# Path signatures, a lambda attention layer, and a routed expert layer

A Trainium2 kernel in raw Bass, and a series of changes to it. Each change is traced through the code, then its result is given.

`signatures` handles 32 tiles of 126 tokens in a loop skewed over several tiles: GpSimd and VectorE form outer products, TensorE turns them into sums in PSUM, ScalarE and VectorE take those out, and the sync engine stores the results to DRAM. `middle` walks 16 groups of four batch items through lambda attention, normalises and gates each token, and lets GpSimd scatter token rows into `routed`, which was filled beforehand with rows marked `NOBODY`. `experts` loads 39 blocks of 128 rows from `routed` into a ring of eight `XS` buffers and runs the expert layers on them. Every engine has its own instruction stream, and counting semaphores carry the ordering between engines, including which engine may next touch a PSUM bank.

## The inputs

The reference program's inputs, by name, type and shape:

~~~text
x: float32 [64, 64, 7]
L0_tok_W: float32 [128, 4680]
L0_tok_b: float32 [128]
L0_attn_Wq: float32 [128, 128]
L0_attn_bq: float32 [128]
L0_attn_Wk: float32 [128, 16]
L0_attn_bk: float32 [16]
L0_attn_Wv: float32 [128, 16]
L0_attn_bv: float32 [16]
L0_attn_gq: float32 [128]
L0_attn_betaq: float32 [128]
L0_attn_gv: float32 [16]
L0_attn_betav: float32 [16]
L0_attn_Wpos: float32 [16, 1, 3, 3]
L0_attn_Wout: float32 [128, 128]
L0_attn_bout: float32 [128]
L0_ffn_gate_w: float32 [8, 128]
L0_ffn_w1: float32 [8, 512, 128]
L0_ffn_w2: float32 [8, 128, 512]
L0_ffn_w3: float32 [8, 512, 128]
L0_ffn_sw1: float32 [512, 128]
L0_ffn_sw2: float32 [128, 512]
~~~

## The kernel

This version passes the check below. Parts that the changes do not touch are left out, as marked.

~~~python
import concourse.bass as bass
from concourse import mybir
from contextlib import ExitStack
import numpy as np
f32 = mybir.dt.float32
f32r = mybir.dt.float32r
i32 = mybir.dt.int32
u32 = mybir.dt.uint32
ALU = mybir.AluOpType
ACT = mybir.ActivationFunctionType
AX = mybir.AxisListType
NB, S, F = 64, 63, 128
C = 8
NT, TOK = 32, 126
N = NB * S
DK, NH = 16, 8
QKV = F + 2 * DK
C3, C2 = C ** 3, C ** 2
TAIL = C2 + C + 1
NCH = C3 // 128
EPS = 1e-5
SP = 64
VB = 18 * SP + SP
HALF = DK // 2 * SP
GB = 4
NG = NB // GB
E, I = 8, 512
SLOTS = 39
IDC, HC, ROW = F, F + 4, 2 * F + 4
REGION = 4096
FILL, FILLS = 9, 30
NOBODY = 1 << 20
RB = 6
K_ID, K_LX, K_LI, K_LR, K_ONE, K_MB, K_REV, K_IO = 0, 128, 254, 380, 506, 634, 642, 650
K_CV = K_IO + SLOTS
K_BD = K_CV + 2
K_RUN = K_BD + 3 * 8 + NH + 3 * 8
K_NE = K_RUN + E
K_END = K_NE + E
P_GQ, P_BETAQ, P_BQ, P_GV, P_BETAV, P_BV = range(6)
class Links:
    def __init__(self, eng, sem):
        self.eng, self.sem, self.base, self.n = eng, sem, 0, 0
# ... lines 44 to 46 left out
    def wait(self):
        self.eng.wait_ge(self.sem, self.base + self.n)
# ... lines 49 to 59 left out
def on(k, low, high):
    return not isinstance(k, int) or low <= k < high
def hold_waits(eng, turn):
    eng.nop().then_inc(turn, 1)
def wait_from_one(eng, sem, value):
    if not isinstance(value, int) or value > 0:
        eng.wait_ge(sem, value)
def build(nc, path_now, path_next, path_first, wsig, consts, token_ids, tok_b, qkv_b, bout_b, vecs, wqkv, wpos, wout,
          gate_w, sw1, sw2, w13, w2, out):
    q_raw = nc.dram_tensor("q_raw", [N, F], f32, kind="Internal").ap()
    k_raw = nc.dram_tensor("k_raw", [N, DK], f32, kind="Internal").ap()
    v_raw = nc.dram_tensor("v_raw", [N, DK], f32, kind="Internal").ap()
    v_pad = nc.dram_tensor("v_pad", [2, NB, VB], f32, kind="Internal").ap()
    pat_q = nc.dram_tensor("pat_q", [2, S, F], f32, kind="Internal").ap()
    h_rows = nc.dram_tensor("h_rows", [N, ROW - IDC], f32, kind="Internal").ap()
    routed = nc.dram_tensor("routed", [FILL * FILLS * 128, ROW], f32, kind="Internal").ap()
    out_rows = out.rearrange("b s f -> (b s) f")
    with ExitStack() as whole:
        def keep(name, shape, dt=f32):
            return whole.enter_context(nc.sbuf_tensor(name, shape, dt))
        K = keep("K", [128, K_END])
        ident, ident_t = K[:, K_ID:K_ID + 128], K[0:TOK, K_ID:K_ID + TOK]
        before, upto_now = K[0:TOK, K_LX:K_LX + TOK], K[0:TOK, K_LI:K_LI + TOK]
        PV = keep("PV", [128, 6])
# ... lines 84 to 88 left out
        WP, WO, GW = keep("WP", [100, 128]), keep("WO", [128, F]), keep("GW", [F, E])
        W1h, W1l = (keep(n, [F, E, 2 * I], f32r) for n in ("W1h", "W1l"))
        OF, RO = keep("OF", [1, SLOTS], i32), keep("RO", [1, SLOTS], i32)
        PS = [whole.enter_context(nc.psum_tensor(f"PS{n}", [128, 512], f32)) for n in range(8)]
        early_in = whole.enter_context(nc.semaphore("early_in"))
# ... lines 94 to 97 left out
def signatures(nc, m):
# ... lines 99 to 104 left out
    with ExitStack() as ctx:
        def sb(name, shape, dt=f32):
            return ctx.enter_context(nc.sbuf_tensor(name, shape, dt))
        def sem(name):
            return ctx.enter_context(nc.semaphore(name))
# ... lines 110 to 113 left out
        INC, TOP = (sb(n, [TOK, 2, C3]) for n in ("INC", "TOP"))
        AXs = sb("AXs", [TOK, 2, TAIL])
        AS = sb("AS", [128, NCH, TOK])
        Ah, Al = (sb(n, [128, 2, NCH + 1, TOK], f32r) for n in ("Ah", "Al"))
        WR = sb("WR", [128, 2, 2, 512])
        Wh, Wl = (sb(n, [128, NCH + 1, 2, 512], f32r) for n in ("Wh", "Wl"))
        Vt = sb("Vt", [TOK, 2, C])
        Z = sb("Z", [TOK, 2, F])
# ... lines 122 to 124 left out
        ST, MV, SD = sb("ST", [TOK, 2, 6]), sb("MV", [TOK, 2, 2]), sb("SD", [TOK, 2, 2])
        XN = sb("XN", [TOK, 2, F])
        XT = sb("XT", [128, 2, TOK])
        QS = sb("QS", [TOK, 2, QKV])
        H, HB, boutb = sb("H", [TOK, 2, F]), sb("HB", [TOK, 2, F]), sb("boutb", [TOK, F])
        spare = W1l[:].bitcast(f32)
        STG = spare[:, E - NCH + 1:E].rearrange("p c (h n) -> p c h n", h=2)
        SR1, SR2 = spare[:, NCH, 0:I], spare[:, NCH, I:2 * I].rearrange("p (i f) -> p i f", f=F)
        WRW = sb("WRW", [F, 2, I])
        nobody = sb("nobody", [128, ROW])
        psA = PS[0][:, 0:NCH * TOK].rearrange("p (c s) -> p c s", c=NCH)
        psT = PS[1][:, 0:NCH * TOK].rearrange("p (c s) -> p c s", c=NCH)
        psB = PS[6][0:TAIL, F:F + TOK]
        psU = [[PS[2 + 2 * u + h][0:TOK, :].rearrange("p (d o) -> p d o", d=4) for h in range(2)] for u in range(2)]
        psH = PS[6][0:TOK, 0:F]
        psX = PS[7][:, 0:TOK]
# ... lines 141 to 160 left out
        BY_POOL = 2
        psS = [PS[n][0:TOK, :] for n in (7, 4, 5, 7)]
        def outer(eng, o, a, b, ts):
            n = ts.stop - ts.start
            return eng.tensor_tensor(o[:, ts], a[:, ts].unsqueeze(3).broadcast_to([TOK, n, C, C]),
                                     b[:, ts].unsqueeze(2).broadcast_to([TOK, n, C, C]), ALU.mult)
        def run_steps(eng, step, after={}, extra=None, first=2):
            for k in range(-1, 4):
                step(k, k % 2)
                if k in after:
                    after[k]()
            for k in range(4, 2 * first):
                step(k, k % 2)
            if extra:
                with eng.Fori(first, first + E) as j:
                    for u in range(2):
                        step(j * 2 + u, u)
                        extra(j, u)
                first += E
            with eng.Fori(first, 15) as j:
                for u in range(2):
                    step(j * 2 + u, u)
            for k in range(30, NT + 2):
                step(k, k % 2)
        @block.sync
        def _(sp):
# ... lines 187 to 194 left out
            for to, src in ((WP[:], wpos), (GW[:], gate_w), (WO[:], wout), (SR1, sw1), (SR2, sw2)):
                sp.dma_start(to, src).then_inc(early_in, 16)
            sp.dma_start(h_rows[:, 0:HC - IDC], token_ids).then_inc(ids_set, 16)
            sp.wait_ge(nobody_set, 2)
            def step(k, u):
                if on(k - 2, 0, NT):
                    t = k - 2
                    sp.wait_ge(qs_ready, t + 1)
                    sp.dma_start(q_raw[bass.ds(t * TOK, TOK), :], QS[:, u, 0:F]).then_inc(qs_stored[u], 16)
                    sp.dma_start(k_raw[bass.ds(t * TOK, TOK), :], QS[:, u, F:F + DK]).then_inc(qs_stored[u], 16)
                    sp.dma_start(v_raw[bass.ds(t * TOK, TOK), :], QS[:, u, F + DK:QKV]).then_inc(qs_stored[u], 16)
                    sp.wait_ge(hb_ready, t + 1)
                    sp.dma_start(h_rows[bass.ds(t * TOK, TOK), HC - IDC:ROW - IDC], HB[:, u]).then_inc(h_stored[u], 16)
                    if on(k - 2, 0, FILLS):
                        sp.dma_start(routed[bass.ds(t * FILL * 128, FILL * 128), :].rearrange("(t p) c -> p t c", p=128),
                                     nobody[:].unsqueeze(1).broadcast_to([128, FILL, ROW])).then_inc(routed_set, 16)
            def load_w1(j, u):
                n = (j - 2) * 2 + u
                sp.wait_ge(w1_lo, n + 1)
                sp.dma_start(WRW[:, u], w13[:, bass.ds(j - 2, 1), I * u:I * u + I].rearrange("p e i -> p (e i)")).then_inc(w1_in[u], 16)
            run_steps(sp, step, extra=load_w1)
            for u in range(2):
                sp.wait_ge(qs_stored[u], 48 * NT // 2)
                sp.wait_ge(h_stored[u], 16 * NT // 2)
            sp.wait_ge(routed_set, 16 * FILLS)
            sp.wait_ge(ids_set, 16)
        @block.gpsimd
        def _(pool):
            pool.memset(A2X[:, :, C2 + C:TAIL], 1.0).then_inc(consts_set, 1)
            pool.memset(eps[:], EPS).then_inc(consts_set, 1)
            pool.memset(nobody[:], 0.0).then_inc(nobody_set, 1)
            pool.wait_ge(nobody_set, 1)
            pool.memset(nobody[:, IDC:IDC + 1].bitcast(i32), NOBODY).then_inc(nobody_set, 1)
            pool.sem_inc(w1_lo, 2)
            def second_horner(ts):
                outer(pool, A2T, C4h, Vthird, ts).then_inc(a2t_ready, 1)
# ... lines 231 to 236 left out
            def others():
                second_horner(slice(8, NT))
            def sums_ready():
                pool.wait_ge(a2_ready, 4)
                pool.wait_ge(w_lo_dve, NCH + 1 - BY_POOL)
                pool.wait_ge(small_in, 80)
                pool.wait_ge(s_hi, 2)
                pool.tensor_tensor(S1l[:], SR1, S1h[:].bitcast(f32), ALU.subtract).then_inc(s_lo, 1)
                pool.tensor_tensor(S2[:, :, 1], SR2, S2[:, :, 0].bitcast(f32), ALU.subtract).then_inc(s_lo, 1)
            def step(k, u):
                if on(k - 1, 0, NT):
                    pool.wait_ge(h_ready, k)
                    if isinstance(k, int):
                        if k >= 3:
                            pool.wait_ge(h_stored[1 - u], 16 * ((k - 1) // 2))
                    else:
                        pool.wait_ge(h_stored[1 - u], freed[u])
                    pool.tensor_tensor(HB[:, 1 - u], H[:, 1 - u], boutb[:], ALU.add).then_inc(hb_ready, 1)
                t = k + 1
                if on(t, 0, NT):
                    wait_from_one(pool, at_done, t - 1)
                    pool.tensor_tensor(
                        TOP[:, 1 - u].rearrange("p (a b) -> p a b", b=C),
                        A2T[:, bass.ds(t, 1)].rearrange("p t a b -> p (t a b)").unsqueeze(2).broadcast_to([TOK, C2, C]),
                        Vhalf[:, bass.ds(t, 1)].broadcast_to([TOK, C2, C]), ALU.mult).then_inc(top_ready, 1)
            def w1_low(j, u):
                pool.wait_ge(w1_hi, (j - 3) * 2 + u + 1)
# ... lines 264 to 285 left out
        def _(act):
            for c in range(NCH + 1):
                act.wait_ge(wsig_in[c], 16)
                act.activation(Wh[:, c], raw[c], ACT.Copy).then_inc(w_hi, 1)
            act.wait_ge(a2_ready, 2)
            act.wait_ge(a2x_ready, 1)
            act.wait_ge(consts_set, 2)
            def step(k, u):
                if on(k + 1, 0, NT):
                    wait_from_one(act, at_done, k)
                    act.activation(AXs[:, 1 - u], A2X[:, bass.ds(k + 1, 1)].rearrange("p t c -> p (t c)"), ACT.Copy).then_inc(ax_ready, 1)
                if on(k + 1, 0, NT):
                    act.wait_ge(tt_done, k + 2)
                    wait_from_one(act, al_ready, k + 1)
                    act.activation(AS[:], psT, ACT.Copy).then_inc(tt_ready, 1)
                if on(k - 1, 0, NT):
                    act.wait_ge(mv_ready, k)
                    act.activation(SD[:, 1 - u, 0:1], MV[:, 1 - u, 1:2], ACT.Sqrt, bias=eps[0:TOK, :]).then_inc(sd_ready, 1)
                if on(k + 1, 0, NT):
                    act.wait_ge(at_done, k + 2)
                    wait_from_one(act, u1_done, k)
                    act.activation(Ah[0:TAIL, 1 - u, NCH], psB, ACT.Copy).then_inc(ah_ready, 1)
                    act.wait_ge(as_ready, k + 2)
                    act.activation(Ah[:, 1 - u, 0:NCH], AS[:], ACT.Copy).then_inc(ah_ready, 1)
                if on(k - 1, 0, NT):
                    act.wait_ge(xt_done, k)
                    wait_from_one(act, qkv_done, k - 2)
                    act.activation(XT[:, 1 - u], psX, ACT.Copy).then_inc(xt_ready, 1)
            def shared_high():
                act.wait_ge(a2_ready, 4)
                act.wait_ge(early_in, 16 * 5)
                act.activation(S1h[:], SR1, ACT.Copy).then_inc(s_hi, 1)
                act.activation(S2[:, :, 0], SR2, ACT.Copy).then_inc(s_hi, 1)
            def w1_high(j, u):
                act.wait_ge(w1_in[u], (j - 3) * 16 + 16)
                act.activation(W1h[:, bass.ds(j - 3, 1), I * u:I * u + I].rearrange("p e i -> p (e i)"), WRW[:, u],
                               ACT.Copy).then_inc(w1_hi, 1)
            run_steps(act, step, after={0: shared_high}, extra=w1_high, first=3)
        @block.vector
        def _(dve):
            L = Links(dve, dve_link)
# ... lines 327 to 336 left out
            def first_horner(ts):
                L.link(outer(dve, E3, C3h, Vhalf, ts))
# ... lines 339 to 360 left out
            def combine(u, h, first, last):
                for d in range(4):
# ... lines 363 to 369 left out
                    else:
                        L.link(ins)
            def step(k, u):
                w = 1 - u
                if on(k + 1, 0, NT):
                    t = k + 1
                    wait_from_one(dve, at_done, k)
                    dve.tensor_tensor(INC[:, w].rearrange("p (a b) -> p a b", b=C),
                                      A2X[:, bass.ds(t, 1), 0:C2].rearrange("p t c -> p (t c)").unsqueeze(2).broadcast_to([TOK, C2, C]),
                                      V[:, bass.ds(t, 1)].broadcast_to([TOK, C2, C]), ALU.mult).then_inc(inc_ready, 1)
                    if isinstance(k, int) and k == -1:
                        weights_low()
                if on(k - 1, 0, NT):
                    dve.wait_ge(u1_done, k)
                    dve.wait_ge(c0_done, k)
                    combine(w, 1, False, z_ready)
                if on(k - 2, 0, NT):
                    t = k - 2
                    dve.wait_ge(qkv_done, k - 1)
                    if isinstance(k, int):
                        if t >= 2:
                            dve.wait_ge(qs_stored[u], 48 * (t // 2))
                    else:
                        dve.wait_ge(qs_stored[u], stored[0])
                    dve.tensor_tensor(QS[:, u], psQKV, qkvb[:], ALU.add).then_inc(qs_ready, 1)
                    L.made(dve.bn_stats(stQ[:, bass.ds(t, 1)].rearrange("p t c -> p (t c)"), psQT))
                    dve.bn_stats(stV[:, bass.ds(t, 1)].rearrange("p t c -> p (t c)"), psVT).then_inc(stats_done, 1)
                if on(k - 1, 0, NT):
                    t = k - 1
                    dve.wait_ge(h_done, k)
                    wait_from_one(dve, hb_ready, k - 2)
                    ht = H[:, w]
                    dve.tensor_tensor(ht, psH, tokb[:], ALU.add).then_inc(h_ready, 1)
                    dve.wait_ge(h_ready, k)
                    dve.memset(carrier[:], 0.0)
                    L.link(dve.bn_stats(ST[:, w], ht))
                    dve.memset(carrier[:], 0.0)
                    dve.bn_aggr(MV[:, w], ST[:, w]).then_inc(mv_ready, 1)
                if on(k + 1, 0, NT):
                    dve.wait_ge(at_done, k + 2)
                    dve.wait_ge(tt_ready, k + 2)
                    dve.tensor_tensor(AS[:], psA, AS[:], ALU.add).then_inc(as_ready, 1)
                if on(k, 0, NT):
                    L.link(dve.tensor_copy(Vt[:, u], V[:, bass.ds(k, 1)].rearrange("p t c -> p (t c)")))
                    dve.wait_ge(u0_done, k + 1)
                    combine(u, 0, True, c0_done)
                if on(k - 1, 0, NT):
                    dve.wait_ge(sd_ready, k)
                    L.link(dve.reciprocal(SD[:, w, 1:2], SD[:, w, 0:1]))
                    wait_from_one(dve, xt_done, k - 2)
                    dve.tensor_scalar(XN[:, w], ht, MV[:, w, 0:1], SD[:, w, 1:2], ALU.subtract, ALU.mult).then_inc(xn_ready, 1)
                if on(k + 1, 0, NT):
                    dve.wait_ge(ah_ready, 2 * (k + 2))
                    L.made(dve.tensor_tensor(Al[:, w, 0:NCH], AS[:], Ah[:, w, 0:NCH].bitcast(f32), ALU.subtract))
                    dve.tensor_tensor(Al[0:TAIL, w, NCH], psB, Ah[0:TAIL, w, NCH].bitcast(f32), ALU.subtract).then_inc(al_ready, 1)
# ... lines 425 to 438 left out
        def _(pe):
            pe.wait_ge(const_in, 16)
            pe.wait_ge(e2_ready, 1)
            def level2(q):
                pe.matmul(psS[q], before, E2[:, 8 * q:8 * q + 8].rearrange("p t a b -> p (t a b)"),
                          start=True, stop=True).then_inc(s2_done, 1)
            level2(0)
            pe.wait_ge(a2_ready, 2)
# ... lines 447 to 449 left out
            def half(k, u, h, done):
# ... lines 451 to 457 left out
                ins.then_inc(done, 1)
            def step(k, u):
                w = 1 - u
                if on(k, 0, NT):
                    if isinstance(k, int) and k == 0:
                        pe.wait_ge(w_lo_pool, BY_POOL)
                        pe.wait_ge(w_lo_dve, NCH + 1 - BY_POOL)
                    pe.wait_ge(ah_ready, 2 * (k + 1))
                    wait_from_one(pe, c0_done, k - 1)
                    half(k, u, 0, u0_done)
                if on(k - 2, 0, NT):
                    if isinstance(k, int) and k == 2:
                        pe.wait_ge(small_in, 80)
                    pe.wait_ge(xt_ready, k - 1)
                    wait_from_one(pe, stats_done, k - 2)
                    pe.matmul(psQKV, XT[:, u], wqkv_s[:], start=True, stop=True)
                    pe.matmul(psQT, wqkv_s[:, 0:F], XT[:, u], start=True, stop=True)
                    pe.matmul(psVT, wqkv_s[:, F + DK:QKV], XT[:, u], start=True, stop=True).then_inc(qkv_done, 1)
                if on(k - 1, 0, NT):
                    pe.wait_ge(z_ready, k)
                    wait_from_one(pe, h_ready, k - 1)
                    pe.matmul(psH, upto_now, Z[:, w], start=True, stop=True).then_inc(h_done, 1)
                if on(k + 1, 0, NT):
                    pe.wait_ge(top_ready, k + 2)
                    wait_from_one(pe, al_ready, k + 1)
                    for c in range(NCH):
                        ins = pe.transpose(psT[:, c], TOP[:, w, 128 * c:128 * c + 128], ident_t)
                    ins.then_inc(tt_done, 1)
                    pe.wait_ge(inc_ready, k + 2)
                    pe.wait_ge(ax_ready, k + 2)
                    for c in range(NCH):
                        pe.matmul(psA[:, c], INC[:, w, 128 * c:128 * c + 128], before, start=True, stop=True)
                    if on(k - 1, 0, NT):
                        pe.wait_ge(h_ready, k)
                    pe.transpose(psB, AXs[:, w], ident_t).then_inc(at_done, 1)
                if on(k, 0, NT):
                    wait_from_one(pe, z_ready, k - 1)
                    half(k, u, 1, u1_done)
                if on(k - 1, 0, NT):
                    pe.wait_ge(xn_ready, k)
                    wait_from_one(pe, stats_done, k - 1)
                    pe.transpose(psX, XN[:, w], ident_t).then_inc(xt_done, 1)
            run_steps(pe, step, after={-1: others, 0: lambda: pe.wait_ge(a2_ready, 4)})
def middle(nc, m):
    K, ident, ident_t, PV, eps, carrier, stQ, stV, PS = (m[n] for n in "K ident ident_t PV eps carrier stQ stV PS".split())
    q_raw, k_raw, v_raw, v_pad, pat_q, h_rows, routed, w2 = (m[n] for n in "q_raw k_raw v_raw v_pad pat_q h_rows routed w2".split())
    WP, GW, WO, S1h, S1l, S2, W2, OF, RO, early_in = (m[n] for n in "WP GW WO S1h S1l S2 W2 OF RO early_in".split())
    with ExitStack() as ctx:
        def sb(name, shape, dt=f32):
            return ctx.enter_context(nc.sbuf_tensor(name, shape, dt))
        def sem(name):
            return ctx.enter_context(nc.semaphore(name))
        G8, IC, HV, CT = NB // 8, I // 128, DK // 2, 2 * TOK
        NM = NG // 2
        P = sb("P", [128, GB, DK, SP])
        flat, n_k, n_v = P[:].rearrange("p b v s -> p (b v s)"), G8 * S, S * DK
        KR, KS = (flat[:, n * n_k:(n + 1) * n_k].rearrange("p (g s) -> p g s", g=G8) for n in range(2))
        VR = flat[:, 2 * n_k:2 * n_k + n_v].rearrange("p (s k) -> p s k", s=S)
        VN = flat[:, 2 * n_k + n_v:2 * n_k + 2 * n_v].rearrange("p (s k) -> p s k", s=S)
        VP = W2[:].rearrange("p e i h f -> p (e i h f)")[:, 0:VB]
        by_key = "b s k -> b (s k)"
        kmax, ksum, krec = (sb(n, [128, G8]) for n in ("kmax", "ksum", "krec"))
        mvq, mvv = sb("mvq", [128, 2]), sb("mvv", [DK, 2])
        BNP, BNR = sb("BNP", [128, 4]), sb("BNR", [2, 128])
        bnt = sb("bnt", [128, 4])
        PQ = sb("PQ", [128, 2, S])
        KT, VT = sb("KT", [S, NB, DK]), sb("VT", [S, NB, 4, 4])
        KH = sb("KH", [S, 2, GB, NH, DK])
        WPh, WPm, W36 = sb("WPh", [100, 128], f32r), sb("WPm", [100, 128]), sb("W36", [100, 128], f32r)
        IM = sb("IM", [100, 2, VB + 2 * HALF], f32r)
        QR = sb("QR", [128, 2, GB, S])
        QN = sb("QN", [128, 2, GB, SP])
        LS = sb("LS", [128, GB * DK])
        LC = sb("LC", [128, 2, GB * DK, NH])
        YC = sb("YC", [128, 2, GB, S])
        R = sb("R", [TOK, RB, 2, ROW])
        ST, MV, SD = sb("ST2", [TOK, 2, 2, 6]), sb("MV2", [TOK, 2, 2, 2]), sb("SD2", [TOK, 2, 2, 2])
        XG = sb("XTg", [128, 2, CT])
        X2h, X2l = sb("X2h", [128, 2, CT], f32r), sb("X2l", [128, 2, CT], f32r)
        GF = sb("GF", [128, IC, CT])
        Gh, Gl = sb("Gh", [128, IC, CT], f32r), sb("Gl", [128, IC, CT], f32r)
        WR2 = sb("WR2", [128, 2, IC, F])
        LG, OH, RK = sb("LG", [TOK, 2, 4, E]), sb("OH", [TOK, 2, 4, E]), sb("RK", [TOK, 4, E])
        lmax, top, eq = sb("lmax", [TOK, 4]), sb("top", [TOK, 4]), sb("eq", [TOK, 4, E])
        RUN, csum = sb("RUN", [TOK, NM + 1, E]), sb("csum", [TOK, E])
        posf, POS = sb("posf", [TOK, 4]), sb("POS", [TOK, NT], i32)
        n_i, tiles_e, ends, starts, step_e, ones_e = (
            sb(n, [1, E], i32 if n == "n_int" else f32) for n in ("n_int", "tiles_e", "ends", "starts", "step_e", "ones_e"))
        GE, GD = (WR2[0:1, n].rearrange("p i f -> p (i f)")[:, 0:(E - 1) * SLOTS].rearrange("p (e n) -> p e n", e=E - 1) for n in range(2))
        of_slot, ro_slot = sb("of_slot", [1, SLOTS]), sb("ro_slot", [1, SLOTS])
        k_in, v_in, vp_set, bv_done = sem("k_in"), sem("v_in"), sem("vp_set"), sem("bv_done")
        bn_ready, sdv_ready, bnp_ready, bnt_done, bnr_ready = sem("bn_ready"), sem("sdv_ready"), sem("bnp_ready"), sem("bnt_done"), sem("bnr_ready")
        pat_stored, pat_in, w36_ready = sem("pat_stored"), sem("pat_in"), sem("w36_ready")
        ks_ready, exp_done, k_ready, v_ready, vn_ready = sem("ks_ready"), sem("exp_done"), sem("k_ready"), sem("v_ready"), sem("vn_ready")
        v_stored, kt_done, vt_done, kvt_ready = sem("v_stored"), sem("kt_done"), sem("vt_done"), sem("kvt_ready")
        im_in, q_in = [sem("im_in0"), sem("im_in1")], [sem("q_in0"), sem("q_in1")]
# ... lines 554 to 575 left out
        def rows(g, lo, hi):
            return R[:, g % RB, :, lo:hi]
        block = ctx.enter_context(nc.Block())
        @block.sync
        def _(sp):
# ... lines 581 to 583 left out
            def load_h(g):
                src = h_rows[g * CT:g * CT + CT, :].rearrange("(t p) c -> p t c", p=TOK)
                sp.dma_start(rows(g, IDC, ROW), src).then_inc(h_in[g % RB], 16)
            def load_im(g):
                for c in range(4):
                    for hb in range(2):
                        src = v_pad[c % 2, g * GB + 2 * hb:g * GB + 2 * hb + 2, :]
                        sp.dma_start(IM[64 * hb + 9 * c:64 * hb + 9 * c + 9, g % 2].bitcast(f32),
                                     bass.AP(src.tensor, src.offset, [[SP, 3], [1, 3], [1, VB + 2 * HALF]])).then_inc(im_in[g % 2], 16)
            def load_w2(e):
                sp.dma_start(WR2[:, e % 2], w2[:, e]).then_inc(w2_in[e % 2], 16)
            sp.dma_start(KR, k_raw.rearrange("n k -> (n k)").rearrange("(g p s) -> p g s", g=G8, p=128)).then_inc(k_in, 16)
            for c in range(2):
                sp.dma_start(VR[NB * c:NB * c + NB], v_raw.rearrange("(b s) k -> b s k", b=NB)).then_inc(v_in, 16)
            load_q(0)
            load_h(0)
            sp.wait_ge(bnr_ready, 1)
            sp.dma_start(pat_q, BNR[0:2, :].unsqueeze(1).broadcast_to([2, S, F])).then_inc(pat_stored, 16)
            sp.wait_ge(pat_stored, 16)
            sp.dma_start(PQ[:], bass.AP(pat_q.tensor, 0, [[S, 128], [S * F, 2], [1, S]])).then_inc(pat_in, 16)
            sp.wait_ge(v_ready, 2)
            sp.dma_start(v_pad.rearrange("c b n -> (c b) n"), VP.bitcast(f32)).then_inc(v_stored, 16)
# ... lines 606 to 626 left out
        def _(pool):
            L = Links(pool, pool_link)
# ... lines 629 to 631 left out
            def scatter(g):
                pool.wait_ge(pos_ready, g // 2 + 1)
                pool.wait_ge(bs_ready, g + 1)
                for t in range(2):
                    pool.indirect_dma_start(routed, bass.IndirectOffsetOnAxis(POS[:, 2 * g + t:2 * g + t + 1], 0),
                                            R[:, g % RB, t], None).then_inc(scattered[g % RB], 16)
            def step(k):
                w, f, g = (k + 1) % 2, k - 2, k - 1
                if on(f, 0, NG):
                    for h in range(2):
                        hs = slice(2 * h, 2 * h + 2)
                        pool.wait_ge(gh_ready, 2 * f + h + 1)
                        pool.wait_ge(gf_ready, 2 * f + h + 1)
                        pool.tensor_tensor(Gl[:, hs], GF[:, hs], Gh[:, hs].bitcast(f32), ALU.subtract).then_inc(gl_ready, 1)
                if on(k, 0, NG):
                    pool.wait_ge(ls_ready, k + 1)
                    wait_from_one(pool, yc_done, k - 1)
                    pool.tensor_tensor(LC[:, k % 2], LS[:].unsqueeze(2).broadcast_to([128, GB * DK, NH]),
                                       K[:, K_MB:K_MB + NH].unsqueeze(1).broadcast_to([128, GB * DK, NH]), ALU.mult).then_inc(lc_ready, 1)
                if on(k + 1, 0, NG):
                    pool.wait_ge(q_in[w], 16 * ((k + 1) // 2 + 1))
                    wait_from_one(pool, p_ready, 4 * k)
                    wait_from_one(pool, yc_done, k)
                    L.link(pool.tensor_tensor(QN[:, w, :, 0:S], QR[:, w], PQ[:, 0:1].broadcast_to([128, GB, S]), ALU.mult))
                    pool.tensor_tensor(QN[:, w, :, 0:S], QN[:, w, :, 0:S], PQ[:, 1:2].broadcast_to([128, GB, S]), ALU.add).then_inc(qn_ready, 1)
                if on(g, 0, NG):
                    pool.wait_ge(xg_ready, 2 * g + 2)
                    wait_from_one(pool, up_done, 2 * (g - 1))
                    pool.tensor_tensor(X2l[:, g % 2], XG[:, g % 2], X2h[:, g % 2].bitcast(f32), ALU.subtract).then_inc(xl_ready, 1)
                if on(k - 2, 0, E):
                    e = k - 2
                    pool.wait_ge(w2_hi, e + 1)
                    pool.tensor_tensor(W2[:, e, :, 1], WR2[:, e % 2], W2[:, e, :, 0].bitcast(f32), ALU.subtract).then_inc(w2_lo, 1)
                if on(k - 4, 0, NG):
                    scatter(k - 4)
# ... lines 667 to 671 left out
        def _(act):
            act.wait_ge(bn_ready, 2)
            act.activation(bnt[:, 0:1], mvq[:, 1:2], ACT.Sqrt, bias=eps[:]).then_inc(sdv_ready, 1)
            act.activation(bnt[0:DK, 1:2], mvv[:, 1:2], ACT.Sqrt, bias=eps[0:DK]).then_inc(sdv_ready, 1)
            act.wait_ge(bnt_done, 1)
            act.activation(BNR[:], PS[6][0:2, 0:128], ACT.Copy).then_inc(bnr_ready, 1)
            act.wait_ge(ks_ready, 1)
            act.activation(KS, KS, ACT.Exp).then_inc(exp_done, 1)
            act.wait_ge(kt_done, 1)
            for h in range(2):
                act.activation(KT[:, 32 * h:32 * h + 32].rearrange("p b k -> p (b k)"), PS[h][0:S, :], ACT.Copy).then_inc(kvt_ready, 1)
            act.wait_ge(vt_done, 1)
            for h in range(2):
                act.activation(VT[:, :, :, 2 * h:2 * h + 2].rearrange("p b j r -> p r j b"),
                               PS[2 + h][0:S, :].rearrange("p (r j b) -> p r j b", j=4, b=NB), ACT.Copy).then_inc(kvt_ready, 1)
            act.wait_ge(kvt_ready, 4)
            def gelu(g, h):
                act.wait_ge(up_done, 2 * g + h + 1)
                wait_from_one(act, down_done, g)
                act.activation(Gh[:, 2 * h:2 * h + 2], psU[h], ACT.Gelu).then_inc(gh_ready, 1)
                act.activation(GF[:, 2 * h:2 * h + 2], psU[h], ACT.Gelu).then_inc(gf_ready, 1)
            def step(k):
                w, f, g = (k + 1) % 2, k - 2, k - 1
                if on(f, 0, NG):
                    gelu(f, 1)
                if on(g, 0, NG):
                    act.wait_ge(sum_done, 2 * g + 2)
                    wait_from_one(act, ht_done, g - 1)
                    act.activation(YC[:, g % 2], psY[:, :, 0:S], ACT.Copy).then_inc(yc_ready, 1)
                if on(k + 1, 0, NG):
                    wait_from_one(act, lam_done, k)
                    act.activation(KH[:, w], KT[:, (k + 1) * GB:(k + 2) * GB].unsqueeze(2).broadcast_to([S, GB, NH, DK]),
                                   ACT.Copy).then_inc(kh_ready, 1)
                if on(k - 2, 0, E):
                    e = k - 2
                    act.wait_ge(w2_in[e % 2], 16 * (e // 2 + 1))
                    act.activation(W2[:, e, :, 0], WR2[:, e % 2], ACT.Copy).then_inc(w2_hi, 1)
                if on(g, 0, NG):
                    act.wait_ge(mv_ready, 2 * (g + 1))
                    act.activation(SD[:, g % 2, :, 0], MV[:, g % 2, :, 1], ACT.Sqrt, bias=eps[0:TOK, :]).then_inc(sd_ready, 1)
                    act.wait_ge(xt_done, g + 1)
                    wait_from_one(act, gate_done, g - 1)
                    wait_from_one(act, xl_ready, g - 1)
                    wait_from_one(act, up_done, 2 * (g - 1))
                    act.activation(X2h[:, g % 2], psX, ACT.Copy).then_inc(xg_ready, 1)
                    act.activation(XG[:, g % 2], psX, ACT.Copy).then_inc(xg_ready, 1)
                    act.wait_ge(gate_done, g + 1)
                    wait_from_one(act, oh_ready, g // 2 - 1)
                    act.activation(LG[:, g // 2 % 2, 2 * (g % 2):2 * (g % 2) + 2], psG, ACT.Copy).then_inc(lg_ready, 1)
                if on(k + 1, 0, NG):
                    act.wait_ge(lam_done, k + 2)
                    wait_from_one(act, lc_ready, k + 1)
                    act.activation(LS[:], psL.rearrange("p b v -> p (b v)"), ACT.Copy).then_inc(ls_ready, 1)
                if on(g, 0, NG):
                    gelu(g, 0)
            for k in range(-1, NG + 2):
                step(k)
        @block.vector
        def _(dve):
            L = Links(dve, dve_link)
# ... lines 732 to 749 left out
            L.link(dve.tensor_reduce(kmax[:], KR, AX.X, ALU.max))
            dve.tensor_tensor(KS, KR, kmax[:].unsqueeze(2).broadcast_to([128, G8, S]), ALU.subtract).then_inc(ks_ready, 1)
            dve.wait_ge(bv_done, 1)
            dve.wait_ge(v_in, 32)
            L.link(dve.tensor_tensor(VN, VR, psV[:, 0:1].broadcast_to([2 * NB, S, DK]), ALU.mult))
            dve.tensor_tensor(VN, VN, psV[:, 1:2].broadcast_to([2 * NB, S, DK]), ALU.add).then_inc(vn_ready, 1)
            dve.wait_ge(vn_ready, 1)
            dve.wait_ge(vp_set, 1)
# ... lines 758 to 760 left out
            dve.wait_ge(v_ready, 1)
            dve.tensor_tensor(values[NB:2 * NB], by_step[NB:2 * NB], values[NB:2 * NB].bitcast(f32), ALU.subtract).then_inc(v_ready, 1)
            L.link(dve.tensor_copy(WPh[:], WP[:]))
            L.link(dve.tensor_scalar(WPm[:], WP[:], K[0:100, K_CV + 1:K_CV + 2], None, ALU.mult))
# ... lines 765 to 767 left out
            L.link(dve.reciprocal(krec[:], ksum[:]))
            dve.tensor_tensor(KS, KS, krec[:].unsqueeze(2).broadcast_to([128, G8, S]), ALU.mult).then_inc(k_ready, 1)
            dve.tensor_copy(RUN[:, 0], K[0:TOK, K_RUN:K_RUN + E]).then_inc(run_ready, 1)
            L.link(dve.memset(ones_e[:], 1.0))
# ... lines 772 to 780 left out
            def choose(m):
# ... lines 782 to 786 left out
                L.link(dve.tensor_reduce(top[:], eq[:], AX.X, ALU.max))
                dve.tensor_tensor(oh, rev, top[:].unsqueeze(2).broadcast_to([TOK, 4, E]), ALU.is_equal).then_inc(oh_ready, 1)
                dve.wait_ge(oh_ready, m + 1)
                dve.wait_ge(run_ready, m + 1)
                L.link(dve.tensor_reduce(csum[:], oh.rearrange("p t e -> p e t"), AX.X, ALU.add))
                dve.tensor_tensor(RUN[:, m + 1], RUN[:, m], csum[:], ALU.add).then_inc(run_ready, 1)
            def place(m):
                dve.wait_ge(rank_done, m + 1)
                L.link(dve.tensor_tensor(RK[:], psR, OH[:, m % 2], ALU.mult))
                L.link(dve.tensor_reduce(posf[:], RK[:], AX.X, ALU.add))
                dve.tensor_copy(POS[:, 4 * m:4 * m + 4], posf[:]).then_inc(pos_ready, 1)
            def step(k):
                f, g = k - 2, k - 1
                u = g % 2
                if on(k, 0, NG):
                    dve.wait_ge(qn_ready, k + 1)
                    wait_from_one(dve, sum_done, 2 * k - 1)
                    products(k, 0)
                    products(k, 1)
                if on(g, 0, NG):
                    dve.wait_ge(ht_done, g + 1)
                    dve.wait_ge(h_in[g % RB], 16 * (g // RB + 1))
                    h1 = rows(g, HC, ROW)
                    dve.tensor_tensor(h1, psH, h1, ALU.add).then_inc(h1_ready, 1)
                    dve.wait_ge(h1_ready, g + 1)
                    for t in range(2):
                        L.made(dve.bn_stats(ST[:, u, t], R[:, g % RB, t, HC:ROW]))
                    L.wait()
                    dve.memset(carrier[:], 0.0)
                    for t in range(2):
                        dve.bn_aggr(MV[:, u, t], ST[:, u, t]).then_inc(mv_ready, 1)
                if on(f, 0, NG):
                    dve.wait_ge(down_done, f + 1)
                    base = rows(f, HC, ROW)
                    L.link(dve.tensor_tensor(base, psF[:, :, 0], base, ALU.add))
                    dve.tensor_tensor(base, psF[:, :, 1], base, ALU.add).then_inc(bs_ready, 1)
                if on(g, 0, NG):
                    dve.wait_ge(sd_ready, g + 1)
                    L.link(dve.reciprocal(SD[:, u, :, 1], SD[:, u, :, 0]))
                    for t in range(2):
                        ins = dve.tensor_scalar(R[:, g % RB, t, 0:F], R[:, g % RB, t, HC:ROW], MV[:, u, t, 0:1], SD[:, u, t, 1:2],
                                                ALU.subtract, ALU.mult)
                        if t == 0:
                            L.made(ins)
                    ins.then_inc(xn_ready, 1)
                if on(k, 0, NG):
                    wait_from_one(dve, sum_done, 2 * k)
                    products(k, 2)
                    products(k, 3)
                if k % 2 and on((k - 3) // 2, 0, NM):
                    place((k - 3) // 2)
                if k % 2 == 0 and on((k - 2) // 2, 0, NM):
                    choose((k - 2) // 2)
# ... lines 840 to 859 left out
        def _(pe):
# ... lines 861 to 873 left out
            ins.then_inc(kt_done, 1)
            pe.wait_ge(kvt_ready, 4)
            pe.wait_ge(w36_ready, 1)
            pe.wait_ge(early_in, 16 * 5)
            def conv(g, q):
                h, pair = q // 2, q % 2
                wait_from_one(pe, p_ready, 4 * g + q - 1)
                if q == 0:
                    pe.wait_ge(im_in[g % 2], 128 * (g // 2 + 1))
                for hb in range(2):
                    r = 64 * hb
                    ins = pe.matmul(PS[2 * pair + hb][:, :], W36[r:r + 36], IM[r:r + 36, g % 2, VB * pair + HALF * h:VB * pair + HALF * h + HALF],
                                    start=True, stop=True)
                ins.then_inc(conv_done, 1)
# ... lines 888 to 912 left out
            def rank(m):
# ... lines 914 to 918 left out
                for t in range(3):
                    pe.matmul(psR[:, t + 1:4], ones, oh[:, t:t + 1].broadcast_to([TOK, 3 - t, E]), start=False, stop=False)
                pe.matmul(psR, ones, RUN[:, m:m + 1].broadcast_to([TOK, 4, E]), start=False, stop=True).then_inc(rank_done, 1)
            def step(k):
                w, f, g = (k + 1) % 2, k - 2, k - 1
# ... lines 924 to 926 left out
                    add_products(g, 1)
                if on(k, 0, NG):
                    conv(k, 2)
                if on(g, 0, NG):
                    pe.wait_ge(yc_ready, g + 1)
                    pe.wait_ge(ls_ready, min(k + 1, NG))
                    if k == NG:
                        pe.wait_ge(pos_ready, (k - 4) // 2 + 1)
                    for t in range(2):
                        ins = pe.matmul(psH[:, t], YC[:, g % 2, 2 * t:2 * t + 2].rearrange("p b s -> p (b s)"), WO[:], start=True, stop=True)
                    ins.then_inc(ht_done, 1)
                if on(f, 0, NG):
                    down(f)
                if on(k, 0, NG):
# ... lines 941 to 966 left out
                if on(k + 1, 0, NG):
                    pe.wait_ge(kh_ready, k + 2)
                    if on(g, 0, NG):
                        pe.wait_ge(lg_ready, g + 1)
                    if k % 2 and k >= 3:
                        pe.wait_ge(pos_ready, (k - 3) // 2 + 1)
                    for b in range(GB):
                        ins = pe.matmul(psL[:, b], KH[:, w, b].rearrange("p h k -> p (h k)"), VT[:, (k + 1) * GB + b].rearrange("p j r -> p (j r)"), start=True, stop=True)
                    ins.then_inc(lam_done, 1)
                    conv(k + 1, 0)
            for k in range(-1, NG + 2):
                step(k)
            pe.wait_ge(pos_ready, NM)
            pe.wait_ge(run_ready, NM + 1)
            pe.matmul(psN, K[0:TOK, K_ONE:K_ONE + 1], RUN[:, NM], start=True, stop=True).then_inc(counted, 1)
def experts(nc, m):
    K, ident, PS, OF, RO, W1h, W1l, W2 = (m[n] for n in "K ident PS OF RO W1h W1l W2".split())
    routed, out_rows = m["routed"], m["out_rows"]
    with ExitStack() as ctx:
        def sb(name, shape, dt=f32):
            return ctx.enter_context(nc.sbuf_tensor(name, shape, dt))
        def sem(name):
            return ctx.enter_context(nc.semaphore(name))
        IC, XB = I // 128, 8
        XS = sb("XS", [128, XB, ROW])
        Xh, Xl = (sb(n, [F, 2, 128], f32r) for n in ("Xh", "Xl"))
        SG, GX = sb("SG", [128, 2, I]), sb("GX", [128, 2, I])
        Gh, Gl = (sb(n, [128, 2, IC, 128], f32r) for n in ("GTh", "GTl"))
        OS = sb("OS", [128, 2, F])
# ... lines 996 to 1005 left out
        def _(sp):
            for k in range(SLOTS):
# ... lines 1008 to 1010 left out
                r = sp.value_load(RO[0:1, k:k + 1], min_val=0, max_val=(FILL * FILLS - 1) * 128)
                sp.dma_start(XS[:, k % XB], routed[bass.ds(r, 128), :]).then_inc(xs_in[k % XB], 16)
        @block.gpsimd
        def _(pool):
# ... lines 1015 to 1021 left out
        def _(act):
            for k in range(-1, SLOTS + 1):
                u, w = k % 2, 1 - k % 2
                if on(k + 1, 0, SLOTS):
                    act.wait_ge(xt_done, k + 2)
                    wait_from_one(act, up_done, 2 * k)
                    act.activation(Xh[:, w], psX, ACT.Copy).then_inc(xh_ready, 1)
                if on(k, 0, SLOTS):
                    act.wait_ge(up_done, 2 * k + 1)
                    wait_from_one(act, gx_ready, k - 1)
                    act.activation(SG[:, u], psU[u][0], ACT.Silu).then_inc(sg_ready, 1)
                if on(k - 1, 0, SLOTS):
                    act.wait_ge(gt_done, k)
                    wait_from_one(act, y_done, k - 2)
                    act.activation(Gh[:, w], psT, ACT.Copy).then_inc(gh_ready, 1)
        @block.vector
        def _(dve):
            L = Links(dve, dve_link)
# ... lines 1040 to 1092 left out
def lay_out(x, L0_tok_W, L0_tok_b, L0_attn_Wq, L0_attn_bq, L0_attn_Wk, L0_attn_bk, L0_attn_Wv, L0_attn_bv,
# ... lines 1094 to 1105 left out
    def tokens(a):
        return a.reshape(NT, TOK, C).transpose(1, 0, 2)
    W = np.asarray(L0_tok_W)
# ... lines 1109 to 1114 left out
    K = np.zeros((128, K_END), np.float32)
# ... lines 1116 to 1131 left out
    def rows(a, n):
        return np.broadcast_to(np.asarray(a)[None, :], (n, len(a)))
# ... lines 1134 to 1151 left out
INPUTS = ("path_now", "path_next", "path_first", "wsig", "consts", "token_ids", "tok_b", "qkv_b", "bout_b", "vecs", "wqkv", "wpos",
          "wout", "gate_w", "sw1", "sw2", "w13", "w2")
def kernel(**inputs):
# ... lines 1155 to 1159 left out
    for name in INPUTS:
        a = np.ascontiguousarray(laid[name])
        arrays[f"in_{name}"] = a
        args.append(nc.dram_tensor(f"in_{name}", a.shape, mybir.dt.from_np(a.dtype), kind="ExternalInput").ap())
    args.append(nc.dram_tensor("out_h", (NB, S, F), f32, kind="ExternalOutput").ap())
# ... lines 1165 to 1168 left out
~~~

## The check

Each version is built for the chip and then run in the instruction-level simulator with its race detector on. The run must end, and the outputs must be finite and agree with the reference within bounds. A version can fail by a data race (a PSUM bank conflict among them), a semaphore race, a deadlock, NaN or inf, wrong values, a read of memory that it has not written, or a refusal by the build. The simulator fills memory that was never written with NaN and refuses most reads of bytes that still belong to an earlier tile.

## Change 1, to the kernel above

~~~diff
--- before.py
+++ after.py
@@ -27,8 +27,9 @@
 E, I = 8, 512
 SLOTS = 39
 IDC, HC, ROW = F, F + 4, 2 * F + 4
+IDROW = HC
 REGION = 4096
-FILL, FILLS = 9, 30
+FILL, FILLS = 17, 16
 NOBODY = 1 << 20
 RB = 6
 K_ID, K_LX, K_LI, K_LR, K_ONE, K_MB, K_REV, K_IO = 0, 128, 254, 380, 506, 634, 642, 650
@@ -131,7 +132,7 @@
         STG = spare[:, E - NCH + 1:E].rearrange("p c (h n) -> p c h n", h=2)
         SR1, SR2 = spare[:, NCH, 0:I], spare[:, NCH, I:2 * I].rearrange("p (i f) -> p i f", f=F)
         WRW = sb("WRW", [F, 2, I])
-        nobody = sb("nobody", [128, ROW])
+        nobody = sb("nobody", [128, IDROW])
         psA = PS[0][:, 0:NCH * TOK].rearrange("p (c s) -> p c s", c=NCH)
         psT = PS[1][:, 0:NCH * TOK].rearrange("p (c s) -> p c s", c=NCH)
         psB = PS[6][0:TAIL, F:F + TOK]
@@ -205,14 +206,13 @@
                     sp.dma_start(v_raw[bass.ds(t * TOK, TOK), :], QS[:, u, F + DK:QKV]).then_inc(qs_stored[u], 16)
                     sp.wait_ge(hb_ready, t + 1)
                     sp.dma_start(h_rows[bass.ds(t * TOK, TOK), HC - IDC:ROW - IDC], HB[:, u]).then_inc(h_stored[u], 16)
-                    if on(k - 2, 0, FILLS):
-                        sp.dma_start(routed[bass.ds(t * FILL * 128, FILL * 128), :].rearrange("(t p) c -> p t c", p=128),
-                                     nobody[:].unsqueeze(1).broadcast_to([128, FILL, ROW])).then_inc(routed_set, 16)
-            def load_w1(j, u):
+            def fill_and_load(j, u):
                 n = (j - 2) * 2 + u
+                sp.dma_start(routed[bass.ds(n * FILL * 128, FILL * 128), 0:IDROW].rearrange("(t p) c -> p t c", p=128),
+                             nobody[:].unsqueeze(1).broadcast_to([128, FILL, IDROW])).then_inc(routed_set, 16)
                 sp.wait_ge(w1_lo, n + 1)
                 sp.dma_start(WRW[:, u], w13[:, bass.ds(j - 2, 1), I * u:I * u + I].rearrange("p e i -> p (e i)")).then_inc(w1_in[u], 16)
-            run_steps(sp, step, extra=load_w1)
+            run_steps(sp, step, extra=fill_and_load)
             for u in range(2):
                 sp.wait_ge(qs_stored[u], 48 * NT // 2)
                 sp.wait_ge(h_stored[u], 16 * NT // 2)
@@ -521,13 +521,13 @@
         BNP, BNR = sb("BNP", [128, 4]), sb("BNR", [2, 128])
         bnt = sb("bnt", [128, 4])
         PQ = sb("PQ", [128, 2, S])
-        KT, VT = sb("KT", [S, NB, DK]), sb("VT", [S, NB, 4, 4])
+        KT, VT = sb("KT", [S, NB, DK]), sb("VT", [S, NB, DK])
         KH = sb("KH", [S, 2, GB, NH, DK])
         WPh, WPm, W36 = sb("WPh", [100, 128], f32r), sb("WPm", [100, 128]), sb("W36", [100, 128], f32r)
         IM = sb("IM", [100, 2, VB + 2 * HALF], f32r)
         QR = sb("QR", [128, 2, GB, S])
         QN = sb("QN", [128, 2, GB, SP])
-        LS = sb("LS", [128, GB * DK])
+        LS = sb("LS", [128, GB, 4, 4])
         LC = sb("LC", [128, 2, GB * DK, NH])
         YC = sb("YC", [128, 2, GB, S])
         R = sb("R", [TOK, RB, 2, ROW])
@@ -646,7 +646,7 @@
                 if on(k, 0, NG):
                     pool.wait_ge(ls_ready, k + 1)
                     wait_from_one(pool, yc_done, k - 1)
-                    pool.tensor_tensor(LC[:, k % 2], LS[:].unsqueeze(2).broadcast_to([128, GB * DK, NH]),
+                    pool.tensor_tensor(LC[:, k % 2], LS[:].rearrange("p b j r -> p (b j r)").unsqueeze(2).broadcast_to([128, GB * DK, NH]),
                                        K[:, K_MB:K_MB + NH].unsqueeze(1).broadcast_to([128, GB * DK, NH]), ALU.mult).then_inc(lc_ready, 1)
                 if on(k + 1, 0, NG):
                     pool.wait_ge(q_in[w], 16 * ((k + 1) // 2 + 1))
@@ -682,8 +682,8 @@
                 act.activation(KT[:, 32 * h:32 * h + 32].rearrange("p b k -> p (b k)"), PS[h][0:S, :], ACT.Copy).then_inc(kvt_ready, 1)
             act.wait_ge(vt_done, 1)
             for h in range(2):
-                act.activation(VT[:, :, :, 2 * h:2 * h + 2].rearrange("p b j r -> p r j b"),
-                               PS[2 + h][0:S, :].rearrange("p (r j b) -> p r j b", j=4, b=NB), ACT.Copy).then_inc(kvt_ready, 1)
+                act.activation(VT[:, :, 8 * h:8 * h + 8].rearrange("p b k -> p k b"), PS[2 + h][0:S, :].rearrange("p (k b) -> p k b", b=NB),
+                               ACT.Copy).then_inc(kvt_ready, 1)
             act.wait_ge(kvt_ready, 4)
             def gelu(g, h):
                 act.wait_ge(up_done, 2 * g + h + 1)
@@ -721,7 +721,7 @@
                 if on(k + 1, 0, NG):
                     act.wait_ge(lam_done, k + 2)
                     wait_from_one(act, lc_ready, k + 1)
-                    act.activation(LS[:], psL.rearrange("p b v -> p (b v)"), ACT.Copy).then_inc(ls_ready, 1)
+                    act.activation(LS[:], psL.rearrange("p b (r j) -> p b j r", j=4), ACT.Copy).then_inc(ls_ready, 1)
                 if on(g, 0, NG):
                     gelu(g, 0)
             for k in range(-1, NG + 2):
@@ -971,7 +971,7 @@
                     if k % 2 and k >= 3:
                         pe.wait_ge(pos_ready, (k - 3) // 2 + 1)
                     for b in range(GB):
-                        ins = pe.matmul(psL[:, b], KH[:, w, b].rearrange("p h k -> p (h k)"), VT[:, (k + 1) * GB + b].rearrange("p j r -> p (j r)"), start=True, stop=True)
+                        ins = pe.matmul(psL[:, b], KH[:, w, b].rearrange("p h k -> p (h k)"), VT[:, (k + 1) * GB + b], start=True, stop=True)
                     ins.then_inc(lam_done, 1)
                     conv(k + 1, 0)
             for k in range(-1, NG + 2):
~~~

The change fills only the first `IDROW` columns of `routed`, in sixteen `fill_and_load` transfers, and moves the reordering of value columns from the `VT` copy to the `LS` copy. Two things are to be checked: whether every result kept from the `XS` rows is independent of `routed` columns that neither fill nor scatter wrote, and whether `LC` still receives `LS` in its former (b, j, r) order.

`FILL, FILLS = 17, 16` gives `routed` 34,816 rows of `ROW` = 260 columns. `fill_and_load` runs for n = 0 to 15 and covers 2,176 rows each time, so every row is filled once, but only in columns 0 to 131. Columns 132 to 259 are written by `scatter` alone, for N = 64 * 63 = 4,032 token rows. In `experts`, `sp.dma_start(XS[:, k % XB], routed[bass.ds(r, 128), :])` takes all 260 columns of 128 rows. Since 4,032 is 31.5 * 128, whole blocks that cover the tokens also cover rows without a token. The id `NOBODY` is data inside such a row and does not narrow the load, which therefore reads 128 never-written columns per row, NaN in the simulator. The rule broken at the line is the check's.

`VT` now keeps column 4r + j, and the `LS` copy sends `psL` column 4r + j to position 4j + r. The old `VT` copy made that same swap, so `LC` receives the (b, j, r) order.

Verdict: it produces NaN or inf.

Result: the version produced NaN or inf.

~~~text
NonfiniteError: routed has 640 nan elements, 1.9230769230769231%
~~~

## Change 2, to the kernel above

~~~diff
--- before.py
+++ after.py
@@ -27,8 +27,9 @@
 E, I = 8, 512
 SLOTS = 39
 IDC, HC, ROW = F, F + 4, 2 * F + 4
+IDROW = HC
 REGION = 4096
-FILL, FILLS = 9, 30
+FILL, FILLS = 17, 16
 NOBODY = 1 << 20
 RB = 6
 K_ID, K_LX, K_LI, K_LR, K_ONE, K_MB, K_REV, K_IO = 0, 128, 254, 380, 506, 634, 642, 650
@@ -131,7 +132,7 @@
         STG = spare[:, E - NCH + 1:E].rearrange("p c (h n) -> p c h n", h=2)
         SR1, SR2 = spare[:, NCH, 0:I], spare[:, NCH, I:2 * I].rearrange("p (i f) -> p i f", f=F)
         WRW = sb("WRW", [F, 2, I])
-        nobody = sb("nobody", [128, ROW])
+        nobody = sb("nobody", [128, IDROW])
         psA = PS[0][:, 0:NCH * TOK].rearrange("p (c s) -> p c s", c=NCH)
         psT = PS[1][:, 0:NCH * TOK].rearrange("p (c s) -> p c s", c=NCH)
         psB = PS[6][0:TAIL, F:F + TOK]
@@ -205,14 +206,13 @@
                     sp.dma_start(v_raw[bass.ds(t * TOK, TOK), :], QS[:, u, F + DK:QKV]).then_inc(qs_stored[u], 16)
                     sp.wait_ge(hb_ready, t + 1)
                     sp.dma_start(h_rows[bass.ds(t * TOK, TOK), HC - IDC:ROW - IDC], HB[:, u]).then_inc(h_stored[u], 16)
-                    if on(k - 2, 0, FILLS):
-                        sp.dma_start(routed[bass.ds(t * FILL * 128, FILL * 128), :].rearrange("(t p) c -> p t c", p=128),
-                                     nobody[:].unsqueeze(1).broadcast_to([128, FILL, ROW])).then_inc(routed_set, 16)
-            def load_w1(j, u):
+            def fill_and_load(j, u):
                 n = (j - 2) * 2 + u
+                sp.dma_start(routed[bass.ds(n * FILL * 128, FILL * 128), 0:IDROW].rearrange("(t p) c -> p t c", p=128),
+                             nobody[:].unsqueeze(1).broadcast_to([128, FILL, IDROW])).then_inc(routed_set, 16)
                 sp.wait_ge(w1_lo, n + 1)
                 sp.dma_start(WRW[:, u], w13[:, bass.ds(j - 2, 1), I * u:I * u + I].rearrange("p e i -> p (e i)")).then_inc(w1_in[u], 16)
-            run_steps(sp, step, extra=load_w1)
+            run_steps(sp, step, extra=fill_and_load)
             for u in range(2):
                 sp.wait_ge(qs_stored[u], 48 * NT // 2)
                 sp.wait_ge(h_stored[u], 16 * NT // 2)
@@ -521,13 +521,13 @@
         BNP, BNR = sb("BNP", [128, 4]), sb("BNR", [2, 128])
         bnt = sb("bnt", [128, 4])
         PQ = sb("PQ", [128, 2, S])
-        KT, VT = sb("KT", [S, NB, DK]), sb("VT", [S, NB, 4, 4])
+        KT, VT = sb("KT", [S, NB, DK]), sb("VT", [S, NB, DK])
         KH = sb("KH", [S, 2, GB, NH, DK])
         WPh, WPm, W36 = sb("WPh", [100, 128], f32r), sb("WPm", [100, 128]), sb("W36", [100, 128], f32r)
         IM = sb("IM", [100, 2, VB + 2 * HALF], f32r)
         QR = sb("QR", [128, 2, GB, S])
         QN = sb("QN", [128, 2, GB, SP])
-        LS = sb("LS", [128, GB * DK])
+        LS = sb("LS", [128, GB, 4, 4])
         LC = sb("LC", [128, 2, GB * DK, NH])
         YC = sb("YC", [128, 2, GB, S])
         R = sb("R", [TOK, RB, 2, ROW])
@@ -646,7 +646,7 @@
                 if on(k, 0, NG):
                     pool.wait_ge(ls_ready, k + 1)
                     wait_from_one(pool, yc_done, k - 1)
-                    pool.tensor_tensor(LC[:, k % 2], LS[:].unsqueeze(2).broadcast_to([128, GB * DK, NH]),
+                    pool.tensor_tensor(LC[:, k % 2], LS[:].rearrange("p b j r -> p (b j r)").unsqueeze(2).broadcast_to([128, GB * DK, NH]),
                                        K[:, K_MB:K_MB + NH].unsqueeze(1).broadcast_to([128, GB * DK, NH]), ALU.mult).then_inc(lc_ready, 1)
                 if on(k + 1, 0, NG):
                     pool.wait_ge(q_in[w], 16 * ((k + 1) // 2 + 1))
@@ -682,8 +682,8 @@
                 act.activation(KT[:, 32 * h:32 * h + 32].rearrange("p b k -> p (b k)"), PS[h][0:S, :], ACT.Copy).then_inc(kvt_ready, 1)
             act.wait_ge(vt_done, 1)
             for h in range(2):
-                act.activation(VT[:, :, :, 2 * h:2 * h + 2].rearrange("p b j r -> p r j b"),
-                               PS[2 + h][0:S, :].rearrange("p (r j b) -> p r j b", j=4, b=NB), ACT.Copy).then_inc(kvt_ready, 1)
+                act.activation(VT[:, :, 8 * h:8 * h + 8].rearrange("p b k -> p k b"), PS[2 + h][0:S, :].rearrange("p (k b) -> p k b", b=NB),
+                               ACT.Copy).then_inc(kvt_ready, 1)
             act.wait_ge(kvt_ready, 4)
             def gelu(g, h):
                 act.wait_ge(up_done, 2 * g + h + 1)
@@ -721,7 +721,7 @@
                 if on(k + 1, 0, NG):
                     act.wait_ge(lam_done, k + 2)
                     wait_from_one(act, lc_ready, k + 1)
-                    act.activation(LS[:], psL.rearrange("p b v -> p (b v)"), ACT.Copy).then_inc(ls_ready, 1)
+                    act.activation(LS[:], psL.rearrange("p b (r j) -> p b j r", j=4), ACT.Copy).then_inc(ls_ready, 1)
                 if on(g, 0, NG):
                     gelu(g, 0)
             for k in range(-1, NG + 2):
@@ -930,8 +930,6 @@
                 if on(g, 0, NG):
                     pe.wait_ge(yc_ready, g + 1)
                     pe.wait_ge(ls_ready, min(k + 1, NG))
-                    if k == NG:
-                        pe.wait_ge(pos_ready, (k - 4) // 2 + 1)
                     for t in range(2):
                         ins = pe.matmul(psH[:, t], YC[:, g % 2, 2 * t:2 * t + 2].rearrange("p b s -> p (b s)"), WO[:], start=True, stop=True)
                     ins.then_inc(ht_done, 1)
@@ -971,7 +969,7 @@
                     if k % 2 and k >= 3:
                         pe.wait_ge(pos_ready, (k - 3) // 2 + 1)
                     for b in range(GB):
-                        ins = pe.matmul(psL[:, b], KH[:, w, b].rearrange("p h k -> p (h k)"), VT[:, (k + 1) * GB + b].rearrange("p j r -> p (j r)"), start=True, stop=True)
+                        ins = pe.matmul(psL[:, b], KH[:, w, b].rearrange("p h k -> p (h k)"), VT[:, (k + 1) * GB + b], start=True, stop=True)
                     ins.then_inc(lam_done, 1)
                     conv(k + 1, 0)
             for k in range(-1, NG + 2):
~~~

The change narrows and regroups the `routed` fill, moves the value-column reordering from `VT` to `LS`, and drops the tensor engine's `pos_ready` wait at `k == NG`. Two things are to be checked: whether `place` has finished reading `psR` before the tensor engine next writes its bank, and whether results kept from `XS` never depend on `routed` columns `HC` to `ROW` left unwritten.

The `psH` matmuls read `YC` and `WO`, yet wait on `ls_ready`, raised by the copy out of `psL`; the `psL` matmuls wait on `pos_ready`, raised once `place` has read `psR`. These waits point to one shared bank. `place(6)` runs in VectorE's step 15, after `products(k, 3)`. The last `pos_ready` wait still printed inside TensorE's `step` is at k = 13 and asks for 6, which covers `place(0)` to `place(5)`; at k = 15 its block is off.

At k = NG = 16 only `yc_ready` and `ls_ready` remain, both at 16. `ls_ready` is full after ScalarE's step 14. `yc_ready` follows sums of products that stand ahead of `place(6)`. VectorE's later work waits for `ht_done` 16, which these matmuls raise. Nothing orders the `psR` read before the `psH` write, and the Trainium skill's PSUM page makes such an overlap a collision.

The `XS` load reads all 260 columns while rows without a token have only 132 written. That second fault lies in `experts`, after `middle`, so the bank conflict is met first.

Verdict: it fails with a data race.

Result: the version failed with a data race.

~~~text
PsumBankConflict: PSUM bank conflict (core 0): PE WRITE(PS7) and the earlier DVE READ(PS7) both use PSUM bank 7, partitions 0-31, and nothing orders them: the earlier instruction is DVE instruction #1145 and engine PE is only synchronized with DVE instructions through #1144. Two engines may not access one 2048-byte PSUM bank within the same 32-partition quadrant at the same time, reads included and whether or not their bytes overlap (here partitions 0-125 on DVE and 0-125 on PE): the bank is one single-ported RAM per partition and the hardware does not arbitrate. On trn2 the NEFF runs to completion and NRT reports TRAINIUM_NC_ERROR_TYPE_PSUM_COLLISION (NRT_EXEC_COMPLETED_WITH_ERR, code 1004), a colliding read can return corrupted data and a colliding Activation or DVE write is mostly dropped; measured for every pairing of a PE write, an Activation read or write and a DVE read or write in one block, clean across quadrants and across banks. Order the two with a semaphore wait, or put them on different banks. (neuron-cc's scheduler fences such pairs, in a pass concourse does not run; Tile serializes the accesses to each PSUM bank.)
[cut]
~~~

## Change 3, to the kernel above

This one passes the check and is taken as given; a later change starts from it.

~~~diff
--- before.py
+++ after.py
@@ -971,7 +971,7 @@
                     if k % 2 and k >= 3:
                         pe.wait_ge(pos_ready, (k - 3) // 2 + 1)
                     for b in range(GB):
-                        ins = pe.matmul(psL[:, b], KH[:, w, b].rearrange("p h k -> p (h k)"), VT[:, (k + 1) * GB + b].rearrange("p j r -> p (j r)"), start=True, stop=True)
+                        ins = pe.matmul(psL[:, b], KH[:, w, b].rearrange("p h k -> p (h k)"), VT[:, (k + 1) * GB + b], start=True, stop=True)
                     ins.then_inc(lam_done, 1)
                     conv(k + 1, 0)
             for k in range(-1, NG + 2):
~~~

## Change 4, to the kernel above

~~~diff
--- before.py
+++ after.py
@@ -244,6 +244,7 @@
                 pool.tensor_tensor(S1l[:], SR1, S1h[:].bitcast(f32), ALU.subtract).then_inc(s_lo, 1)
                 pool.tensor_tensor(S2[:, :, 1], SR2, S2[:, :, 0].bitcast(f32), ALU.subtract).then_inc(s_lo, 1)
             def step(k, u):
+                top(k, u)
                 if on(k - 1, 0, NT):
                     pool.wait_ge(h_ready, k)
                     if isinstance(k, int):
@@ -252,6 +253,7 @@
                     else:
                         pool.wait_ge(h_stored[1 - u], freed[u])
                     pool.tensor_tensor(HB[:, 1 - u], H[:, 1 - u], boutb[:], ALU.add).then_inc(hb_ready, 1)
+            def top(k, u):
                 t = k + 1
                 if on(t, 0, NT):
                     wait_from_one(pool, at_done, t - 1)
@@ -544,6 +546,7 @@
         n_i, tiles_e, ends, starts, step_e, ones_e = (
             sb(n, [1, E], i32 if n == "n_int" else f32) for n in ("n_int", "tiles_e", "ends", "starts", "step_e", "ones_e"))
         GE, GD = (WR2[0:1, n].rearrange("p i f -> p (i f)")[:, 0:(E - 1) * SLOTS].rearrange("p (e n) -> p e n", e=E - 1) for n in range(2))
+        probe = sb("probe", [1, 2])
         of_slot, ro_slot = sb("of_slot", [1, SLOTS]), sb("ro_slot", [1, SLOTS])
         k_in, v_in, vp_set, bv_done = sem("k_in"), sem("v_in"), sem("vp_set"), sem("bv_done")
         bn_ready, sdv_ready, bnp_ready, bnt_done, bnr_ready = sem("bn_ready"), sem("sdv_ready"), sem("bnp_ready"), sem("bnt_done"), sem("bnr_ready")
@@ -707,8 +710,10 @@
                     act.wait_ge(w2_in[e % 2], 16 * (e // 2 + 1))
                     act.activation(W2[:, e, :, 0], WR2[:, e % 2], ACT.Copy).then_inc(w2_hi, 1)
                 if on(g, 0, NG):
+                    act.activation(probe[:, 0:1], eps[0:1], ACT.Sqrt)
                     act.wait_ge(mv_ready, 2 * (g + 1))
                     act.activation(SD[:, g % 2, :, 0], MV[:, g % 2, :, 1], ACT.Sqrt, bias=eps[0:TOK, :]).then_inc(sd_ready, 1)
+                    act.activation(probe[:, 1:2], eps[0:1], ACT.Gelu)
                     act.wait_ge(xt_done, g + 1)
                     wait_from_one(act, gate_done, g - 1)
                     wait_from_one(act, xl_ready, g - 1)
~~~

The change issues the `TOP` product ahead of the `HB` addition in the GpSimd step and adds two one-element activations per group that write `probe`. Two things are to be checked: whether the `at_done` and `h_ready` waits in their new order can always be satisfied, and whether the repeated writes of `probe`, which carry no semaphore, are ordered as the race detector requires.

In step k, `top` waits for `at_done` >= k and raises `top_ready` to k + 2; only afterwards does `step` wait for `h_ready` >= k. TensorE brings `at_done` to k in its step k - 2, with `top_ready` k from GpSimd's step k - 2. `h_ready` k needs `h_done` k, then `z_ready` k and `u1_done` k from TensorE's step k - 1, which takes `top_ready` k + 1 from GpSimd's step k - 1. Of `hb_ready`, VectorE asks for k - 2. Each wait reaches back to an earlier GpSimd step, so no circle forms. `at_done` k also frees `TOP[:, 1 - u]`, because the transposes of tile k - 1 precede that increment.

Both `probe` columns are written by ScalarE only and read by nobody. The Trainium skill's PSUM page calls that queue strict FIFO. Column 0 also precedes the `SD` write, whose `sd_ready` leads through `xn_ready` to the `xt_done` wait in the same group. Column 1 precedes the `X2h` and `XG` copies, and the `gate_done` wait follows the gate product, which must read from them, since `gate_done` also guards their overwriting. The input `eps` was awaited through `consts_set`.

Verdict: it passes the check.

Result: the version passed the check.

## Change 5, on top of change 3

~~~diff
--- before.py
+++ after.py
@@ -521,13 +521,13 @@
         BNP, BNR = sb("BNP", [128, 4]), sb("BNR", [2, 128])
         bnt = sb("bnt", [128, 4])
         PQ = sb("PQ", [128, 2, S])
-        KT, VT = sb("KT", [S, NB, DK]), sb("VT", [S, NB, 4, 4])
+        KT, VT = sb("KT", [S, NB, DK]), sb("VT", [S, NB, DK])
         KH = sb("KH", [S, 2, GB, NH, DK])
         WPh, WPm, W36 = sb("WPh", [100, 128], f32r), sb("WPm", [100, 128]), sb("W36", [100, 128], f32r)
         IM = sb("IM", [100, 2, VB + 2 * HALF], f32r)
         QR = sb("QR", [128, 2, GB, S])
         QN = sb("QN", [128, 2, GB, SP])
-        LS = sb("LS", [128, GB * DK])
+        LS = sb("LS", [128, GB, 4, 4])
         LC = sb("LC", [128, 2, GB * DK, NH])
         YC = sb("YC", [128, 2, GB, S])
         R = sb("R", [TOK, RB, 2, ROW])
@@ -646,7 +646,7 @@
                 if on(k, 0, NG):
                     pool.wait_ge(ls_ready, k + 1)
                     wait_from_one(pool, yc_done, k - 1)
-                    pool.tensor_tensor(LC[:, k % 2], LS[:].unsqueeze(2).broadcast_to([128, GB * DK, NH]),
+                    pool.tensor_tensor(LC[:, k % 2], LS[:].rearrange("p b j r -> p (b j r)").unsqueeze(2).broadcast_to([128, GB * DK, NH]),
                                        K[:, K_MB:K_MB + NH].unsqueeze(1).broadcast_to([128, GB * DK, NH]), ALU.mult).then_inc(lc_ready, 1)
                 if on(k + 1, 0, NG):
                     pool.wait_ge(q_in[w], 16 * ((k + 1) // 2 + 1))
@@ -682,8 +682,8 @@
                 act.activation(KT[:, 32 * h:32 * h + 32].rearrange("p b k -> p (b k)"), PS[h][0:S, :], ACT.Copy).then_inc(kvt_ready, 1)
             act.wait_ge(vt_done, 1)
             for h in range(2):
-                act.activation(VT[:, :, :, 2 * h:2 * h + 2].rearrange("p b j r -> p r j b"),
-                               PS[2 + h][0:S, :].rearrange("p (r j b) -> p r j b", j=4, b=NB), ACT.Copy).then_inc(kvt_ready, 1)
+                act.activation(VT[:, :, 8 * h:8 * h + 8].rearrange("p b k -> p k b"), PS[2 + h][0:S, :].rearrange("p (k b) -> p k b", b=NB),
+                               ACT.Copy).then_inc(kvt_ready, 1)
             act.wait_ge(kvt_ready, 4)
             def gelu(g, h):
                 act.wait_ge(up_done, 2 * g + h + 1)
@@ -721,7 +721,7 @@
                 if on(k + 1, 0, NG):
                     act.wait_ge(lam_done, k + 2)
                     wait_from_one(act, lc_ready, k + 1)
-                    act.activation(LS[:], psL.rearrange("p b v -> p (b v)"), ACT.Copy).then_inc(ls_ready, 1)
+                    act.activation(LS[:], psL.rearrange("p b (r j) -> p b j r", j=4), ACT.Copy).then_inc(ls_ready, 1)
                 if on(g, 0, NG):
                     gelu(g, 0)
             for k in range(-1, NG + 2):
~~~

The change stores `VT` with one flat dimension of `DK` in PSUM order and does the (r, j) to (j, r) swap when `psL` is copied into a four-dimensional `LS`. Two things are to be checked: whether the `VT` copy and the `psL` matmul agree on column order and shape, and whether the `LS` copy gives `LC` the same (b, j, r) sequence as before.

Each of `PS[2]` and `PS[3]` holds 512 columns, read as `"p (k b) -> p k b"` with b = 64 and eight values of k. Half h goes to `VT[:, :, 8 * h:8 * h + 8]`, viewed as (k, b) too, so both sides are [63, 8, 64] and `VT` column 8h + k is the bank's own order. The old view split k into (r, j), which makes that column 4r + j with r from 0 to 3. The matmul now takes a [63, 16] slice for the sixteen columns of `psL[:, b]`. Each copy still adds one to `kvt_ready`, and TensorE still waits for 4.

`psL` column 4r + j is read as `"p b (r j) -> p b j r"`, steps 16, 1 and 4, into `LS` of [128, 4, 4, 4], where it lands at 16b + 4j + r. Formerly `VT` held source column 4r + j at 4j + r and `LS` was a straight copy, giving the same position. GpSimd flattens (b, j, r) to 64 elements for `LC`. The copy keeps its waits on `lam_done` and `lc_ready` and its increment of `ls_ready`.

Verdict: it passes the check.

Result: the version passed the check.
